# A change to a kernel

A Trainium2 kernel in raw Bass. Each change is traced through the code before it is run; then its result is given, and at the end why.

## The inputs

From the reference program:

~~~python
kernel_name = 'mk_macaron_d2_jaxref_r8_7b9735'
~~~

The reference program's inputs, by name, type and shape:

~~~text
L0_attn_x: float32 [1, 2048, 128]
L0_attn_wq: float32 [128, 128]
L0_attn_bq: float32 [128]
L0_attn_wk: float32 [128, 128]
L0_attn_bk: float32 [128]
L0_attn_wv: float32 [128, 128]
L0_attn_bv: float32 [128]
L0_attn_wo: float32 [128, 128]
L0_attn_bo: float32 [128]
L0_attn_qn_w: float32 [8]
L0_attn_kn_w: float32 [8]
L0_ffn_gate_w: float32 [8, 128]
L0_ffn_gate_b: float32 [8]
L0_ffn_w1: float32 [8, 512, 128]
L0_ffn_b1: float32 [8, 512]
L0_ffn_w2: float32 [8, 128, 512]
L0_ffn_b2: float32 [8, 128]
L1_attn_A_log: float32 [64]
L1_attn_D: float32 [128]
L1_attn_C_re: float32 [128, 64]
L1_attn_C_im: float32 [128, 64]
L1_attn_log_dt: float32 [128]
L1_ffn_norm1_w: float32 [128]
L1_ffn_norm2_w: float32 [128]
L1_ffn_Wq: float32 [128, 128]
L1_ffn_Wdkv: float32 [64, 128]
L1_ffn_Wuk: float32 [128, 64]
L1_ffn_Wuv: float32 [128, 64]
L1_ffn_Wo: float32 [128, 128]
L1_ffn_ln_g: float32 [64]
L1_ffn_ln_b: float32 [64]
L1_ffn_gate_w: float32 [4, 128]
L1_ffn_gate_b: float32 [4]
L1_ffn_W1: float32 [4, 512, 128]
L1_ffn_b1: float32 [4, 512]
L1_ffn_W2: float32 [4, 128, 512]
L1_ffn_b2: float32 [4, 128]
~~~

## The kernel

This version passes the check below. Parts that the changes do not touch are left out, as marked.

~~~python
from contextlib import ExitStack
import concourse.bass as bass
from concourse import mybir
F32 = mybir.dt.float32
BF16 = mybir.dt.bfloat16
U32 = mybir.dt.uint32
ALU = mybir.AluOpType
ACT = mybir.ActivationFunctionType
AX = mybir.AxisListType
P = 128
T = 2048
NT = T // P
D = 128
NH = 16
HD = D // NH
# ... lines 16 to 21 stand in the diff
GT = 4
NG = NT // GT
GW = GT * P
SLOT = 64
K = 256
MASKED = -1e30
# ... lines 28 to 40 left out
def on_all(ap, offset, n):
    return bass.AP(tensor=ap.tensor, offset=offset, ap=[[0, P], [1, n]])
# ... lines 43 to 46 left out
def cols_of(g):
    return slice(GW * g, GW * g + GW)
class Own:
    def __init__(self, sem):
        self.sem, self.n = sem, 0
# ... lines 52 to 54 left out
def build(nc, ins, out, upto=6):
    with ExitStack() as ctx:
        pe, dve, act, pool, sp = nc.tensor, nc.vector, nc.scalar, nc.gpsimd, nc.sync
        def sb(name, shape, dt=F32):
            return ctx.enter_context(nc.sbuf_tensor(name, shape, dt))
        def sem(name):
            return ctx.enter_context(nc.semaphore(name))
        psum = ctx.enter_context(nc.psum_tensor("psum", [P, 8, GW], F32))
        X, Y, ACC = (sb(n, [P, NT, D]) for n in ("X", "Y", "ACC"))
        YT = sb("YT", [P, T])
# ... lines 65 to 73 left out
        w1_0 = big_w[:, 0:NE0 * HID].rearrange("p (e h) -> p e h", e=NE0)
        w2_0 = big_w[:, NE0 * HID:2 * NE0 * HID].rearrange("p (e c d) -> p e c d", e=NE0, c=HC)
        E_far = big_w[:, :].rearrange("p (a x) -> p a x", a=64)
        w4 = sb("w4", [P, 2 * NE1 * HID])
        w1_1 = w4[:, 0:NE1 * HID].rearrange("p (e h) -> p e h", e=NE1)
        w2_1 = w4[:, NE1 * HID:2 * NE1 * HID].rearrange("p (e c d) -> p e c d", e=NE1, c=HC)
        arena = sb("arena", [P, 112 * K])
        def take(start, n, dt=F32):
            part = arena[:, start:start + n]
            return part if dt is F32 else part.bitcast(dt)
        hidden_flat = take(96 * K, 4096)
        sorted_rows = nc.dram_tensor("sorted_rows", (SLOTS, D), F32).ap()
        made_rows = nc.dram_tensor("made_rows", (T + SLOTS, D), F32).ap()
        slot_row = nc.dram_tensor("slot_row", (SLOTS, 1), U32).ap()
        taps = nc.dram_tensor("taps", (D, 2 * P), F32).ap()
# ... lines 89 to 100 left out
        c_pair, logdt_pair, decay = (sb(n, [P, 64]) for n in ("c_pair", "logdt_pair", "decay"))
        alog_col, back_col, neg_back = (sb(n, [P, 1]) for n in ("alog_col", "back_col", "neg_back"))
        logdt_all, alog_all = window_mask[:].rearrange("p k w -> p (k w)"), bo[:, 0:NS]
        toep = take(0, D * P).rearrange("p (m x) -> p m x", m=D)
        b_in = take(64 * K, D * NS).rearrange("p (m n) -> p m n", m=D)
# ... lines 106 to 122 left out
        def leave_stage():
# ... lines 124 to 126 left out
            for e in (pe, dve, act, pool, sp):
# ... lines 128 to 130 left out
        for g in range(NG):
            sp.dma_start(X[:, rows_of(g), :], x_view[:, rows_of(g), :]).then_inc(x_in[g], 16)
# ... lines 133 to 137 left out
        pair_of = lambda r: bass.AP(tensor=ins["logdt_pair"].tensor, offset=64 * r, ap=[[0, 64], [1, 64]])
        const_loads = ((wqkv[:], ins["wqkv"]), (qk_w[:, 0, :], on_all(ins["L0_attn_qn_w"], 0, HD)),
# ... lines 140 to 144 left out
                       (logdt_pair[0:64, :], pair_of(0)), (logdt_pair[64:128, :], pair_of(1)), (alog_col[0:64, :], ins["alog_col"]),
                       (alog_col[64:128, :], ins["alog_col"]), (back_col[:], ins["back_col"]), (w1_1, ins["w1_1"]), (w2_1, ins["w2_1"]))
        for dst, src in const_loads:
            sp.dma_start(dst, src).then_inc(const_in, 16)
        CONST_IN = 16 * len(const_loads)
        def own_pool(instruction):
            instruction.then_inc(pool_step.sem, pool_step.up())
            pool.wait_ge(pool_step.sem, pool_step.n)
        own_pool(pool.memset(ident[:], 0.0))
        own_pool(pool.affine_select(out=ident[:], in_=ident[:], compare_op=ALU.not_equal, fill=1.0, base=0, pattern=[[-1, P]],
                                    channel_multiplier=1))
# ... lines 156 to 174 left out
        sp.wait_ge(dve_step.sem, dve_step.n)
# ... lines 176 to 178 left out
        sp.wait_ge(set_up, SET_UP)
# ... lines 180 to 214 left out
        def turn_rows_pe(f, src, ready, before, gate=None, n_exp=0, calls=0):
# ... lines 216 to 231 left out
        def turn_rows_act(f, scale_col=None):
            for g in range(NG):
                act.wait_ge(fm_turned, NG * f + g + 1)
                src, dst = psum[:, 6 + g % 2, :], YT[:, cols_of(g)]
                if scale_col is None:
                    act.activation(dst, src, ACT.Copy).then_inc(fm_copied, 1)
# ... lines 238 to 305 left out
        def moe_sp(c):
            n_tiles = TILES[c]
            sp.wait_ge(logits_made, NG * (c + 1))
            sp.dma_start(numbers_view, no_token).then_inc(no_token_out, 16)
            if EXPERTS[c] == NE1:
                sp.dma_start(hidden_flat[:, (NE1 - 1) * D:(2 * NE1 - 1) * D], on_all(ins["L1_ffn_b2"], 0, NE1 * D)).then_inc(bias1_in, 16)
                sp.dma_start(YT[:], on_all(ins["L1_ffn_b1"], 0, NE1 * HID)).then_inc(bias1_in, 16)
            sp.wait_ge(rows_out, 256 * (c + 1))
            sp.wait_ge(routed, c + 1)
            for q in range(CHUNKS[c]):
                lo, hi = chunk(c, q)[0], chunk(c, q)[-1] + 1
                dst = ACC[:, lo:hi, :] if hi <= NT else more[:, lo - NT:hi - NT, :]
                sp.dma_start(dst, sorted_view[:, lo:hi, :]).then_inc(tile_in[q], 16)
            sp.wait_ge(numbers_out, 256 * (c + 1))
            sp.dma_start(row_of_slot[:], numbers_view).then_inc(numbers_back, 16)
        def made_back_sp(c):
            for k in range(2):
                sp.wait_ge(rows_made[k], rows_done(c, CHUNKS[c] - 1, k))
            for g in range(NG):
                sp.dma_start(ACC[:, rows_of(g), :], made_view[:, rows_of(g), :]).then_inc(made_in[g], 16)
# ... lines 326 to 343 left out
        def moe_pe(c, w1, w2):
# ... lines 345 to 355 left out
            def layer1(s):
# ... lines 357 to 363 left out
                pe.matmul(psum[:, s % 2, :], xt[s // GT % 2][:, (s % GT) * P:(s % GT + 1) * P],
                          flat1[:, bass.ds(expert[s] * HID, HID)], start=True, stop=True).then_inc(layer1_made, 1)
# ... lines 366 to 387 left out
        def moe_act(c, scale_col, beside=x_kept):
            n_tiles, tb, cb = TILES[c], TILES_BEFORE[c], CHUNKS_BEFORE[c]
            for s in range(n_tiles + 2):
                if s < n_tiles and s % GT == 0:
# ... lines 392 to 395 left out
                    if scale_col is None:
                        act.activation(xt[q % 2][:, 0:n], psum[:, 6, 0:n], ACT.Copy).then_inc(x_copied, 1)
# ... lines 398 to 406 left out
        def moe_dve(c, b1, b2, bias_in, bias_count, beside=x_kept):
# ... lines 408 to 410 left out
            for s in range(n_tiles + 2):
                if s < n_tiles:
# ... lines 413 to 416 left out
                    dve.tensor_tensor(pre[s % 2], psum[:, s % 2, :], b1[:, bass.ds(expert[s] * HID, HID)], ALU.add).then_inc(pre_made, 1)
# ... lines 418 to 430 left out
        def macaron_ffn(c, f, n, x_ready):
            layer_norm(n, x_ready)
            b1, b2 = take(0, NE0 * HID), take(NE0 * HID, NE0 * D)
            act.dma_start(b1, on_all(ins["L0_ffn_b1"], 0, NE0 * HID)).then_inc(bias0_in, 16)
# ... lines 435 to 455 left out
        def windowed_attention(n, f, x_ready):
# ... lines 457 to 459 left out
            split_q = take(65 * K, GT * NH * SLOT // 2, BF16).rearrange("p (n s) -> p n s", s=SLOT)
# ... lines 461 to 465 left out
            rest = take(105 * K, GT * D).rearrange("p (n d) -> p n d", d=HD)
            bqkv = take(107 * K, 3 * D)
            r_norm = small[:, 0, 0:2 * GT * NH]
            heads = lambda t: t.rearrange("p i (h e) -> p (i h) e", e=HD)
            part_of = lambda t, k: t[:, :, k * HD:(k + 1) * HD]
            Q_PARTS, K_PARTS = ((0, 1, 2), (3, 4), (5,)), ((0, 3, 5), (1, 4), (2,))
            def project_sp():
                for k, b in enumerate(("L0_attn_bq", "L0_attn_bk", "L0_attn_bv")):
                    sp.dma_start(bqkv[:, k * D:(k + 1) * D], on_all(ins[b], 0, D)).then_inc(w_bias_in, 16)
                sp.wait_ge(w_values, NT)
                sp.wait_ge(w_part, 6 * NG)
                sp.dma_start(v_prev[W:P, :, :], v_own[0:P - W, :, :]).then_inc(v_shifted, 16)
                sp.dma_start(v_prev[0:W, 1:NT, :], v_own[P - W:P, 0:NT - 1, :]).then_inc(v_shifted, 16)
            def project_pool():
# ... lines 480 to 483 left out
                for g in range(NG):
                    rows = heads(raws[g % 2][:, 1, :, :])
                    pool.wait_ge(w_scaled, g + 1)
                    pool.tensor_tensor(rows, rows, qk_w[:, 1, :].unsqueeze(1).broadcast_to([P, GT * NH, HD]), ALU.mult).then_inc(w_weighed, 1)
                pool.wait_ge(w_part, 6 * NG)
                pool.memset(v_prev[0:W, 0:1, :], 0.0).then_inc(v_padded, 1)
            def project_pe():
# ... lines 491 to 504 left out
                def to_slots(g):
                    pe.wait_ge(w_part, 6 * g + 6)
                    pe.wait_ge(w_copied, 6 * g + 6)
                    for k, src in enumerate((split_q, split_k)):
                        src = src.rearrange("p (i h) s -> p i (h s)", i=GT)
                        for i in range(GT):
                            r = 8 * g + GT * k + i
                            half = psum[:, 4 + r % 2, :].bitcast(BF16).rearrange("p (a t) -> p a t", a=8)
# ... lines 513 to 525 left out
            def project_act():
                def split_copies(g):
                    for k, (dst, parts) in enumerate(((split_q, Q_PARTS), (split_k, K_PARTS))):
                        if g:
                            act.wait_ge(w_rows_turned, 8 * (g - 1) + 4 + 4 * k)
                        for m in range(2):
                            act.wait_ge(w_part, 6 * g + 3 * k + m + 1)
                            for other in parts[m][1:]:
                                act.activation(part_of(dst, other), part_of(dst, parts[m][0]), ACT.Copy).then_inc(w_copied, 1)
                for k in range(NG + 4):
# ... lines 536 to 546 left out
                    if 0 <= k - 1 < NG:
                        act.wait_ge(w_turned, k)
                        act.activation(YT[:, cols_of(k - 1)], psum[:, 6 + (k - 1) % 2, :], ACT.Copy).then_inc(w_yt, 1)
                    if k < NG:
                        ln_rooted(n, k)
                    if 0 <= k - 4:
                        for r in range(8 * (k - 4), 8 * (k - 4) + 8):
# ... lines 554 to 556 left out
                            act.activation(dst, psum[:, 4 + r % 2, :].bitcast(BF16).rearrange("p (a t) -> p a t", a=8),
                                           ACT.Copy).then_inc(w_rows, 1)
            def project_dve():
                def biased(g):
                    raw, both = raws[g % 2], lambda t: t.rearrange("p (k d) -> p k d", k=2)
                    for i in range(GT):
                        m = GT * g + i
                        dve.wait_ge(w_projected, m + 1)
                        dve.tensor_tensor(raw[:, :, i, :], both(psum[:, i, 0:2 * D]), both(bqkv[:, 0:2 * D]), ALU.add).then_inc(w_raw, 1)
# ... lines 566 to 614 left out
            prob = [YT[:, i * NH * 2 * W:(i + 1) * NH * 2 * W].rearrange("p (h w) -> p h w", h=NH) for i in range(2)]
            prob_t = [take((97 + 4 * i) * K, NH * 2 * W).rearrange("p (h w) -> p h w", h=NH) for i in range(2)]
            per_row = lambda k: take((104 + k) * K, NT * NH).rearrange("p (i h) -> p i h", i=NT)
            mx, ln_, rl, th, inv, fit, shift = (per_row(k) for k in range(1, 8))
# ... lines 619 to 651 left out
            def score_dve():
                def masked(m):
# ... lines 654 to 657 left out
                    dve.tensor_tensor(sc, psum[:, b:b + 2, :].rearrange("p k (h w) -> p (k h) w", w=2 * W),
                                      window_mask[:, min(m, 1), :].unsqueeze(1).broadcast_to([P, NH, 2 * W]), ALU.add).then_inc(s_masked, 1)
# ... lines 660 to 670 left out
                def tanh_sum(m):
                    dve.wait_ge(s_tanh, m + 1)
                    dve.tensor_reduce(th[:, m, :], prob[m % 2], AX.X, ALU.add).then_inc(s_summed, 1)
# ... lines 674 to 680 left out
            def score_pool():
                for m in range(NT):
# ... lines 683 to 685 left out
                    pool.tensor_tensor(prob[m % 2], score[m % 3], bcast(rl[:, m, :], 2 * W), ALU.mult).then_inc(s_prob, 1)
            def score_act():
                for m in range(NT + 2):
# ... lines 689 to 691 left out
                    if 1 <= m <= NT:
                        act.wait_ge(s_prob, m)
                        act.activation(prob[(m - 1) % 2], prob[(m - 1) % 2], ACT.Tanh, scale=0.5).then_inc(s_tanh, 1)
                    if m >= 2:
                        act.wait_ge(s_weighed, m - 1)
                        act.activation(ACC[:, m - 2, :], psum[:, 4 + m % 2, 0:D], ACT.Copy).then_inc(s_out, 1)
# ... lines 698 to 702 left out
            def fitness_dve():
                dve.wait_ge(s_summed, NT)
                chain(dve.tensor_scalar(den, th, 0.5 / T, 1.0, ALU.mult, ALU.add))
# ... lines 706 to 708 left out
                chain(dve.tensor_tensor(fit, den, psum[:, 6, 0:NH].unsqueeze(1).broadcast_to([P, NT, NH]), ALU.mult))
# ... lines 710 to 713 left out
                chain(dve.tensor_tensor(shift, mx, fit, ALU.add))
                dve.tensor_tensor(shift, shift, inv, ALU.subtract).then_inc(f_shift, 1)
                dve.wait_ge(f_grown, 1)
                chain(dve.tensor_tensor(ln_, ln_, shift, ALU.mult))
                chain(dve.reciprocal(ln_, ln_))
                chain(dve.tensor_tensor(ln_, ln_, shift, ALU.mult))
# ... lines 720 to 724 left out
            def fitness_act():
# ... lines 726 to 728 left out
                act.activation(shift, shift, ACT.Exp).then_inc(f_grown, 1)
            def fitness_pe():
                pe.wait_ge(f_inv, 1)
                pe.matmul(psum[:, 6, 0:NH], ones[:], sums, start=True, stop=True).then_inc(f_total, 1)
# ... lines 733 to 759 left out
        l_var, l_var_root, l_lat_normed, l_lat_turned, l_lat_t, l_kv_made, l_kv_act, l_kv_dve = (
            sem(n) for n in ("l_var", "l_var_root", "l_lat_normed", "l_lat_turned", "l_lat_t", "l_kv_made", "l_kv_act", "l_kv_dve"))
        l_padded, l_rotated, l_part, l_copied, l_keys_turned, l_keys_act, l_keys_dve = (
            sem(n) for n in ("l_padded", "l_rotated", "l_part", "l_copied", "l_keys_turned", "l_keys_act", "l_keys_dve"))
        q_projected, q_raw, q_split = sem("q_projected"), sem("q_raw"), sem("q_split")
# ... lines 765 to 774 stand in the diff
        TILES_TO = [sum(TILES_OF[:v]) for v in range(UNITS + 1)]
        ITEMS_TO = [4 * n for n in TILES_TO]
        N_ITEMS = ITEMS_TO[UNITS]
        def plan(far):
            places = []
            start = [ITEMS_TO[v + 1] + LEAD for v in range(UNITS)] + [N_ITEMS + LEAD + 4 * TILES_OF[-1]]
            half_at = [start[v] + (start[v + 1] - start[v]) * s / (2 * TILES_OF[v]) for v in range(UNITS) for s in range(2 * TILES_OF[v])]
            half_at += [half_at[-1] + 2 * k for k in range(1, 24)]
            for v in range(UNITS):
# ... lines 784 to 798 stand in the diff
            number = {e: k for ring in (by_act, by_dve) for k, e in enumerate(ring)}
            return events, number, len(by_act), len(by_dve)
        PLANS = (plan(True), plan(False))
# ... lines 802 to 808 stand in the diff
            lat_t = take(68 * K, T)[0:KV, :]
# ... lines 810 to 816 stand in the diff
                def turn_rows(g):
                    if g >= 2:
                        pe.wait_ge(q_raw, 2 * GT * B + g - 1)
                    for k, i in enumerate(group(g)):
                        pe.wait_ge(l_rows, NT * B + i + 1)
                        mm = pe.transpose(psum[:, 6 + g % 2, k * P:(k + 1) * P], ACC[:, i, :], ident[:])
# ... lines 823 to 855 left out
                def turn_keys(g):
# ... lines 857 to 859 left out
                    for i in range(GT):
# ... lines 861 to 864 left out
                        half = psum[:, i, :].bitcast(BF16).rearrange("p (a t) -> p a t", a=8)
                        for a in range(8):
                            mm = pe.transpose(half[:, a, :], rows[:, i, a * P:(a + 1) * P], identb[:])
# ... lines 868 to 882 left out
            def prepare_act():
                def keys_turned(g):
                    for i in (0, 2):
                        act.wait_ge(l_keys_turned, NT * B + GT * g + i + 1)
                        act.activation(keys[:, :, g * GW + i * P:g * GW + (i + 1) * P],
                                       psum[:, i, :].bitcast(BF16).rearrange("p (a t) -> p a t", a=8), ACT.Copy).then_inc(l_keys_act, 1)
                def keys_copies(g):
                    act.wait_ge(l_keys_turned, NT * B + GT * g) if g else act.wait_ge(l_padded, B + 1)
                    for m in range(2):
                        act.wait_ge(l_part, 12 * B + 3 * g + m + 1)
                        for other in K_PARTS[m][1:]:
                            act.activation(part_of(other), part_of(K_PARTS[m][0]), ACT.Copy).then_inc(l_copied, 1)
                def keys_of(g):
# ... lines 896 to 898 left out
                    for i in (0, 2):
                        act.wait_ge(l_kv_made, NT * B + GT * g + i + 1)
                        act.activation(raw[:, i * NH:(i + 1) * NH, :], psum[:, i, 0:D].rearrange("p (h d) -> p h d", h=NH), ACT.Copy)
                        act.activation(values[:, GT * g + i, :, 0:HD], psum[:, i, D:2 * D].rearrange("p (h d) -> p h d", h=NH),
                                       ACT.Copy).then_inc(l_kv_act, 1)
                act.wait_ge(const_in, CONST_IN)
                for k in range(NG + 10):
# ... lines 906 to 915 left out
                    if 0 <= k - 5 < 2 * GT:
                        i = k - 5
                        act.wait_ge(q_projected, 2 * GT * B + i + 1)
                        if i >= GT:
                            act.wait_ge(q_split, NT * B + i - GT + 1)
                        act.activation(early[0][:, i % GT * NH:(i % GT + 1) * NH, :],
                                       psum[:, 6 + i % 2, 0:D].rearrange("p (h d) -> p h d", h=NH), ACT.Copy).then_inc(q_raw, 1)
                    if 0 <= k - 4 < NG:
                        g = k - 4
                        act.wait_ge(l_lat_made, NG * B + g + 1)
                        act.activation(lat[:, rows_of(g), :], psum[:, 4 + g % 2, 0:GT * KV].rearrange("p (i d) -> p i d", i=GT),
                                       ACT.Copy).then_inc(l_lat, 1)
# ... lines 928 to 941 left out
            def prepare_dve():
                def rotated(g):
                    view = lambda t: t.rearrange("p (i h) d -> p i h d", i=GT)
                    table = lambda k, a, b: rope[:, k, rows_of(g), a:b].unsqueeze(2).broadcast_to([P, GT, NH, b - a])
                    s, d, r = view(raw), view(turned), view(rest)
# ... lines 947 to 953 left out
                    dve.tensor_tensor(turned, turned, rest, ALU.add).then_inc(l_rotated, 1)
                def split(g):
# ... lines 956 to 960 left out
                    src = turned
                    for m in range(3):
                        dve.tensor_copy(part_of(K_PARTS[m][0]), src).then_inc(l_part, 1)
                        dve.wait_ge(l_part, 12 * B + 3 * g + m + 1)
                        if m < 2:
                            chain(dve.tensor_tensor(rest, src, part_of(K_PARTS[m][0]), ALU.subtract))
                            src = rest
                def keys_of(g):
# ... lines 969 to 971 left out
                    for i in (1, 3):
                        dve.wait_ge(l_kv_made, NT * B + GT * g + i + 1)
                        dve.tensor_copy(raw[:, i * NH:(i + 1) * NH, :], psum[:, i, 0:D].rearrange("p (h d) -> p h d", h=NH))
                        dve.tensor_copy(values[:, GT * g + i, :, 0:HD],
                                        psum[:, i, D:2 * D].rearrange("p (h d) -> p h d", h=NH)).then_inc(l_kv_dve, 1)
                def keys_turned(g):
                    for i in (1, 3):
                        dve.wait_ge(l_keys_turned, NT * B + GT * g + i + 1)
                        dve.tensor_copy(keys[:, :, g * GW + i * P:g * GW + (i + 1) * P],
# ... lines 981 to 1021 left out
                        ln_rows(n, k - 1)
                    if k < NG:
                        x_ready(k)
                        ln_statistics(n, k)
            def prepare_pool():
                own_pool(pool.memset(split_k[:, :, 48:64], 0.0))
# ... lines 1028 to 1040 stand in the diff
            prepare_pool()
        def split_query(g, i, raw, rest, turned, split_q):
            s, r, d = (t[:, i * NH:(i + 1) * NH, :] for t in (raw, rest, turned))
            sq = split_q[:, i * NH:(i + 1) * NH, :]
            table = lambda k, lo, hi: rope[:, k, GT * g + i, lo:hi].unsqueeze(1).broadcast_to([P, NH, hi - lo])
            own_pool(pool.tensor_tensor(d, s, table(0, 0, HD), ALU.mult))
            own_pool(pool.tensor_tensor(r[:, :, 0:HALF], s[:, :, HALF:HD], table(1, 0, HALF), ALU.mult))
            own_pool(pool.tensor_tensor(r[:, :, HALF:HD], s[:, :, 0:HALF], table(1, HALF, HD), ALU.mult))
            own_pool(pool.tensor_tensor(d, d, r, ALU.add))
            own_pool(pool.memset(sq[:, :, 48:51], 0.0))
            part = d
            for lo, copies in ((0, 3), (3, 2), (5, 1)):
                dst = sq[:, :, lo * HD:(lo + copies) * HD].rearrange("p h (k d) -> p h k d", k=copies)
                part_copy = pool.tensor_copy(dst, part.unsqueeze(2).broadcast_to([P, NH, copies, HD]))
                if lo == 5:
                    part_copy.then_inc(q_split, 1)
                    break
                own_pool(part_copy)
                own_pool(pool.tensor_tensor(r, part, sq[:, :, lo * HD:(lo + 1) * HD], ALU.subtract))
                part = r
        def latent_attention(B, far):
# ... lines 1062 to 1071 stand in the diff
            turned = small[:, 4:8, :].rearrange("p a (n d) -> p (a n) d", d=HD)
# ... lines 1073 to 1081 stand in the diff
            def bank_of(event):
                return 5 + number[event] % 3
            def item(v, m):
                g = ORDER[v][0]
                i, a, c, r = m // (4 * (g + 1)), m // (2 * (g + 1)) % 2, m // 2 % (g + 1), m % 2
                return i, 2 * a + r, c, min(GW, (GT * g + i + 1) * P - c * GW)
            def attention_pe():
                def pair_free(event, after=0):
                    least = max(number[event] - 1, after)
                    if B or least > 0:
                        pe.wait_ge(a_got, act_base + least)
                def bank_free(event):
                    if B or number[event] >= 3:
                        pe.wait_ge(a_max_got, dve_base + number[event] - 2)
                def turn_queries(event):
                    name, v = event
                    g, hq = ORDER[v]
                    half = psum[:, pair_of(event), :].bitcast(BF16).rearrange("p (a t) -> p a t", a=2)
                    if name == "plain":
                        pe.wait_ge(q_split, NT * B + GT * g + GT)
                    else:
                        pe.wait_ge(a_chained, units + v + 1)
# ... lines 1104 to 1110 stand in the diff
                    v, m = event[1]
                    g, hq = ORDER[v]
                    i, hh, c, w = item(v, m)
                    a, rows, b = hh // 2, slice(SLOT * (hh % 2), SLOT * (hh % 2) + SLOT), bank_of(event)
                    if m == 0:
                        pe.wait_ge(a_got, act_base + number["plain", v] + 1)
                    bank_free(event)
                    mm = pe.matmul(psum[:, b, 0:w], plain_q[v % 2][rows, a, i * P:(i + 1) * P],
                                   keys[rows, 2 * hq + a, c * GW:c * GW + w], start=True, stop=c < g)
# ... lines 1120 to 1122 left out
                def score(event):
                    v, j, a = event[1]
                    g, hq = ORDER[v]
                    off, b = P * max(0, j - GT * g), pair_of(event)
                    pair_free(event, number["shift", v] + 1)
                    for r in range(2):
                        rows = slice(SLOT * r, SLOT * r + SLOT)
                        mm = pe.matmul(psum[:, b + r, off:GW], keys[rows, 2 * hq + a, j * P:(j + 1) * P],
                                       shift_q[v % 2][rows, a, off:GW], start=True, stop=(j < GT * g))
# ... lines 1132 to 1134 left out
                    mm.then_inc(a_put, 1)
                def weigh(v, j):
                    g, hq = ORDER[v]
                    off, t = P * max(0, j - GT * g), 2 * (TILES_TO[v] + j)
                    pe.wait_ge(a_got, act_base + number["score", (v, j, 1)] + 1)
                    if j == 0:
                        pe.wait_ge(a_took, units + v)
                    for hh in range(4):
                        mm = pe.matmul(psum[32 * hh:32 * hh + 9, O_BANK, off:GW], values[:, j, 4 * hq + hh, :],
                                       prob[(t + hh // 2) % N_PROB][:, hh % 2, off:GW], start=(j == 0), stop=(j == TILES_OF[v] - 1),
                                       skip_group_check=True)
                    mm.then_inc(a_weighed, 1)
                def turn_out(event):
                    pe.wait_ge(a_took, units + event[1] + 1)
                    bank_free(event)
                    for i in range(GT):
                        mm = pe.transpose(psum[:, bank_of(event), i * P:(i + 1) * P], ot[:, i * P:(i + 1) * P], ident[:])
# ... lines 1152 to 1156 left out
                for event in events:
                    kind, x = event
                    if kind in ("plain", "shift"):
# ... lines 1160 to 1164 left out
                    elif kind == "weigh":
                        weigh(*x)
                    elif kind == "out":
                        turn_out(event)
                    elif kind == "query":
# ... lines 1170 to 1173 left out
                        mm.then_inc(a_put, 1)
                    elif kind == "rows":
                        pe.wait_ge(a_max_got, dve_base + number["out", LAST[x]] + 1)
# ... lines 1177 to 1179 left out
                        mm.then_inc(a_put, 1)
                    elif kind == "project":
                        pe.wait_ge(a_got, act_base + number["rows", x] + 1)
# ... lines 1183 to 1187 left out
                    elif kind == "states":
                        pe.wait_ge(far_scaled, x + 1)
                        pair_free(event)
                        for a in range(16 * x, 16 * x + 16):
                            q, k = a % 4, a // 4 % 4
                            mm = pe.matmul(psum[32 * q:32 * q + 32, pair_of(event), k * P:(k + 1) * P], pairs2[:], E_far[:, a, 1:P + 1],
# ... lines 1194 to 1199 stand in the diff
                    act.activation(alog_col[:], alog_col[:], ACT.Exp).then_inc(pair_made, 1)
                for event in events:
                    kind, x = event
                    if kind in ("score", "plain", "shift", "query", "rows", "states"):
                        act.wait_ge(a_put, act_base + number[event] + 1)
                        bank = psum[:, pair_of(event), :]
                    if kind == "score":
                        v, j, a = x
                        off, t = P * max(0, j - GT * ORDER[v][0]), 2 * (TILES_TO[v] + j) + a
                        if t >= N_PROB:
                            act.wait_ge(a_weighed, tiles + t // 2 - 2)
                        both = psum[:, pair_of(event):pair_of(event) + 2, off:GW]
                        act.activation(prob[t % N_PROB][:, :, off:GW], both, ACT.Exp, scale=INV_SQRT_HD).then_inc(a_got, 1)
                    elif kind in ("plain", "shift"):
                        if kind == "plain" and x >= 2:
                            act.wait_ge(a_max_put, dve_base + number["max", (x - 2, 4 * TILES_OF[x - 2] - 1)] + 1)
                        dst = (plain_q if kind == "plain" else shift_q)[x % 2]
                        act.activation(dst, bank.bitcast(BF16).rearrange("p (a t) -> p a t", a=2), ACT.Copy).then_inc(a_got, 1)
                    elif kind == "query":
                        act.wait_ge(q_split, NT * B + GT * x)
                        act.activation(raw, bank.rearrange("p (n d) -> p n d", d=HD), ACT.Copy).then_inc(a_got, 1)
# ... lines 1221 to 1227 stand in the diff
                            act.wait_ge(a_max_put, dve_base + number["out", x - 1] + 1)
                        act.activation(ot, psum[:, O_BANK, :], ACT.Copy).then_inc(a_took, 1)
                    elif kind == "square":
                        act.wait_ge(a_max_got, dve_base + number["project", x] + 1)
                        for i in group(x):
                            act.activation(ACC[:, i, :], Y[:, i, :], ACT.Square, accum_out=rstd[:, i:i + 1]).then_inc(o_squared, 1)
                    elif kind == "power":
                        if x == 0:
                            act.wait_ge(rates_made, 1)
                        act.activation(E_far[:, x, :], back, ACT.Exp, scale=logdt_pair[:, x:x + 1]).then_inc(far_made, 1)
            def attention_dve():
                dve.wait_ge(l_lat_t, NG * B + NG)
                dve.memset(psum[:, O_BANK, :], 0.0).then_inc(a_cleared, 1)
                for event in events:
                    kind, x = event
                    if kind in ("max", "out", "project"):
                        dve.wait_ge(a_max_put, dve_base + number[event] + 1)
                        bank = psum[:, bank_of(event), :]
                    if kind == "max":
                        v, m = x
                        i, hh, c, w = item(v, m)
                        dve.tensor_reduce(row_max[:, i * 4 + hh, c:c + 1], bank[:, 0:w], AX.X, ALU.max).then_inc(a_max_got, 1)
                        if m == 4 * TILES_OF[v] - 1:
                            dve.wait_ge(a_max_got, dve_base + number[event] + 1)
                            if units + v:
                                dve.wait_ge(a_chained, units + v)
                            dve.tensor_reduce(shift, row_max[:, :, 0:ORDER[v][0] + 1], AX.X, ALU.max, negate=True).then_inc(a_least, 1)
                            dve.wait_ge(a_least, units + v + 1)
                    elif kind == "out":
                        g, hq = ORDER[x]
                        back_ = bank.rearrange("p (i h s) -> p i h s", i=GT, h=4)
                        chain(dve.reciprocal(inv_sum, back_[:, :, :, 8]))
                        dst = ACC[:, rows_of(g), 4 * hq * HD:(4 * hq + 4) * HD].rearrange("p i (h d) -> p i h d", h=4)
                        dve.tensor_tensor(dst, back_[:, :, :, 0:HD], bcast(inv_sum, HD), ALU.mult).then_inc(a_max_got, 1)
                        dve.wait_ge(a_max_got, dve_base + number[event] + 1)
                    elif kind == "project":
                        dst = Y[:, rows_of(x), :]
                        dve.tensor_tensor(dst, bank.rearrange("p (i d) -> p i d", i=GT), dst, ALU.add).then_inc(a_max_got, 1)
# ... lines 1266 to 1272 stand in the diff
                        own_pool(pool.tensor_copy(heads[:, :, :, 48 + k], src))
                        own_pool(pool.tensor_tensor(rem, src, heads[:, :, :, 48 + k], ALU.subtract))
                        src = rem
                    pool.tensor_copy(heads[:, :, :, 50], src).then_inc(a_chained, 1)
# ... lines 1277 to 1285 stand in the diff
                    pool.wait_ge(far_made, 16 * q + 16)
# ... lines 1287 to 1293 stand in the diff
                    pool.tensor_scalar(logdt_pair[:], logdt_pair[:], alog_col[:, 0:1], -1.0, ALU.mult, ALU.mult).then_inc(rates_made, 1)
                    pool.wait_ge(rates_made, 1)
                for v in range(UNITS):
                    chain_shift(v)
                    if v in tiles_after:
# ... lines 1299 to 1317 stand in the diff
            attention_pool()
            if far:
                attention_sp()
            leave_stage()
        def latent_block(B, n, c, f, x_ready, far):
            latent_prepare(B, n, x_ready)
            latent_attention(B, far)
# ... lines 1325 to 1339 left out
            def beside_dve(s):
                if 0 <= s - 3 < NG:
                    g = s - 3
                    dve.scalar_tensor_tensor(out=X[:, rows_of(g), :], in0=Y[:, rows_of(g), :], scalar=0.5, in1=X[:, rows_of(g), :],
                                             op0=ALU.mult, op1=ALU.add).then_inc(dve_step.sem, dve_step.up())
                    dve.wait_ge(dve_step.sem, dve_step.n)
# ... lines 1346 to 1352 stand in the diff
                                      alog_all.unsqueeze(1).broadcast_to([P, STEP, NS]), ALU.mult).then_inc(near_made, 1)
            def toep_in_of(m):
# ... lines 1355 to 1361 stand in the diff
                if far and s == 7:
                    act.wait_ge(rates_in, 32)
                    act.activation(logdt_all, logdt_all, ACT.Exp).then_inc(rates_made, 1)
                    act.activation(alog_all, alog_all, ACT.Exp).then_inc(rates_made, 1)
                    act.wait_ge(neg_made, 1)
                if far and 0 <= s - 9 < D // STEP:
                    part = b_in[:, STEP * (s - 9):STEP * (s - 8), :]
                    act.wait_ge(near_made, s - 8)
                    act.activation(part, part, ACT.Exp, scale=neg_back[:, 0:1]).then_inc(near_exp, 1)
# ... lines 1371 to 1377 stand in the diff
            made_back_sp(c)
            leave_moe(c)
        r_padded, r_decay, r_skip, r_states_in, r_scanned, r_cleared, r_made, r_rows, r_turned, r_added = (
            sem(n) for n in ("r_padded", "r_decay", "r_skip", "r_states_in", "r_scanned", "r_cleared", "r_made", "r_rows", "r_turned", "r_added"))
        C17 = NT + 1
        def state_space(n, x_ready):
            state_in, states, mult = (take(k * K, 64 * C17) for k in (96, 101, 106))
# ... lines 1385 to 1387 left out
            def ssm_pool():
# ... lines 1389 to 1392 left out
                own_pool(pool.tensor_tensor(ACC[:, :, :], Y[:, :, :], skip_d[:].unsqueeze(1).broadcast_to([P, NT, D]), ALU.mult))
                pool.tensor_tensor(X[:, :, :], X[:, :, :], ACC[:, :, :], ALU.add).then_inc(r_skip, 1)
            def ssm_pe():
# ... lines 1396 to 1410 left out
                st3 = v3(states)
# ... lines 1412 to 1431 left out
            def ssm_dve():
# ... lines 1433 to 1436 left out
                dve.tensor_tensor_scan(states, mult, state_in, 0.0, ALU.mult, ALU.add).then_inc(r_scanned, 1)
# ... lines 1438 to 1444 left out
            def ssm_act():
                act.wait_ge(r_skip, 1)
                for k in range(8):
# ... lines 1448 to 1450 left out
                    act.activation(ysb[k % 4], psum[:, k % 4, :].rearrange("p (k x) -> p k x", k=4)[:, :, ::-1], ACT.Copy).then_inc(r_rows, 1)
# ... lines 1452 to 1468 left out
        for g in range(NG):
# ... lines 1470 to 1472 left out
            sp.wait_ge(x_done, g + 1)
            sp.dma_start(out_view[:, rows_of(g), :], X[:, rows_of(g), :]).then_inc(stored, 16)
        sp.wait_ge(stored, 16 * NG)
        sp.wait_ge(const_in, CONST_IN)
# ... lines 1477 to 1479 left out
def kernel(**inputs):
# ... lines 1481 to 1487 left out
    lay("gate0", g["L0_ffn_gate_w"].T)
    lay("gate1", g["L1_ffn_gate_w"].T)
    for k, (w1, b1, w2, ne) in enumerate((("L0_ffn_w1", "L0_ffn_b1", "L0_ffn_w2", NE0), ("L1_ffn_W1", "L1_ffn_b1", "L1_ffn_W2", NE1))):
        lay(f"w1_{k}", g[w1].transpose(2, 0, 1))
        lay(f"w2_{k}", g[w2].reshape(ne, D, HC, P).transpose(3, 0, 2, 1))
    lay("wqkv", np.concatenate([g["L0_attn_wq"], g["L0_attn_wk"], g["L0_attn_wv"]], axis=1))
    lay("wqd", np.concatenate([g["L1_ffn_Wq"].T, g["L1_ffn_Wdkv"].T], axis=1))
    lay("wukv", np.concatenate([g["L1_ffn_Wuk"].T, g["L1_ffn_Wuv"].T], axis=1))
    lay("wo1", g["L1_ffn_Wo"].T)
    lay("norm_w", np.stack([g["L1_ffn_norm1_w"], g["L1_ffn_norm2_w"]], axis=1))
    lay("ln_gb", np.stack([g["L1_ffn_ln_g"], g["L1_ffn_ln_b"]], axis=1))
    lay("c_pair", g["L1_attn_C_re"].reshape(64, 2 * NS).T)
    lay("logdt_pair", g["L1_attn_log_dt"].reshape(64, 2).T)
    lay("alog_col", g["L1_attn_A_log"][:, None])
# ... lines 1502 to 1508 left out
    half = HD // 2
# ... lines 1510 to 1515 left out
    lay("back", np.tile(np.arange(P, -1, -1, dtype=f), (P, 1)))
# ... lines 1517 to 1525 left out
~~~

## The check

Each version is built for the chip and then run in the instruction-level simulator with its race detector on. The run must end, and the outputs must be finite and agree with the reference within bounds. A version can fail by a data race, a semaphore race, a deadlock, NaN or inf, wrong values, a read of memory that it has not written, or a refusal by the build. The simulator fills memory that was never written with NaN and refuses most reads of bytes that still belong to an earlier tile.

## Change 1, to the kernel above

~~~diff
--- before.py
+++ after.py
@@ -16,6 +16,7 @@
 W = 32
 HID = 512
 HC = HID // P
+HB = HID + HC
 NE0, NE1 = 8, 4
 KV = 64
 NS = 64
@@ -765,10 +766,12 @@
         a_put, a_got, a_max_put, a_max_got = (sem(n) for n in ("a_put", "a_got", "a_max_put", "a_max_got"))
         a_least, a_chained, a_weighed, a_took, a_cleared = (sem(n) for n in ("a_least", "a_chained", "a_weighed", "a_took", "a_cleared"))
         o_squared, o_mean, o_root, o_rows = (sem(n) for n in ("o_squared", "o_mean", "o_root", "o_rows"))
+        zero_out = sem("zero_out")
         back_in, rates_in, pair_made, rates_made, far_made, far_scaled, taps_out, toep_in, neg_made, near_made, near_exp = (
             sem(n) for n in ("back_in", "rates_in", "pair_made", "rates_made", "far_made", "far_scaled", "taps_out", "toep_in",
                              "neg_made", "near_made", "near_exp"))
-        ORDER = [(0, 0), (0, 1)] + [(g, hq) for g in (1, 2, 3) for hq in range(4)] + [(0, 2), (0, 3)]
+        HALVES = [[(g, hq) for hq in (k, k + 1)] for k in (0, 2) for g in range(NG)]
+        ORDER = [unit for half in HALVES[:NG] + HALVES[:NG - 1:-1] for unit in half]
         UNITS, LEAD, N_PROB = len(ORDER), 9, 6
         LAST = {g: max(v for v in range(UNITS) if ORDER[v][0] == g) for g in range(NG)}
         TILES_OF = [GT * (g + 1) for g, _ in ORDER]
@@ -784,15 +787,15 @@
                 places += [(ITEMS_TO[v] + m, "max", (v, m)) for m in range(4 * TILES_OF[v])]
                 places += [(ITEMS_TO[v] - 8 if v else -1, "plain", v), (start[v] - 3.1, "shift", v)]
                 places += [(half_at[2 * (TILES_TO[v] + j) + a] - 0.4, "score", (v, j, a)) for j in range(TILES_OF[v]) for a in range(2)]
-                places += [(half_at[2 * (TILES_TO[v] + j) + 3] - 0.3, "weigh", (v, j)) for j in range(TILES_OF[v])]
+                places += [(half_at[2 * (TILES_TO[v] + j) + 3] + 0.6, "weigh", (v, j)) for j in range(TILES_OF[v])]
                 after = half_at[2 * TILES_TO[v + 1]:]
                 places += [(after[2] - 0.2, "take", v), (after[4] - 0.2, "out", v)]
                 if v in LAST.values():
                     places += [(after[6 + 4 * k] - 0.2, name, ORDER[v][0]) for k, name in enumerate(("rows", "project", "square"))]
-            places += [(ITEMS_TO[2] + 0.2, "query", 2), (ITEMS_TO[6] + 12.2, "query", 3)]
+            places += [(0.2, "query", 2), (ITEMS_TO[3] + 24.2, "query", 3)]
             if far:
-                places += [(ITEMS_TO[6] + 20.3 + 3.5 * a, "power", a) for a in range(64)]
-                places += [(ITEMS_TO[11] + 20.2 + 8 * b, "states", b) for b in range(4)]
+                places += [(ITEMS_TO[5] + 4.3 + 3 * a, "power", a) for a in range(64)]
+                places += [(ITEMS_TO[10] + 6.2 + 8 * b, "states", b) for b in range(4)]
             events = [(kind, x) for _, kind, x in sorted(places, key=lambda p: p[0])]
             by_act = [e for e in events if e[0] in ("score", "plain", "shift", "query", "states", "rows")]
             by_dve = [e for e in events if e[0] in ("max", "out", "project")]
@@ -802,7 +805,7 @@
         ACT_BEFORE, DVE_BEFORE = (0, PLANS[0][2]), (0, PLANS[0][3])
         def latent_prepare(B, n, x_ready):
             keys = take(0, 8 * T // 2, BF16).rearrange("p (a t) -> p a t", a=8)
-            split_q = [take((32 + 8 * i) * K, GT * NH * SLOT // 2, BF16).rearrange("p (n s) -> p n s", s=SLOT) for i in range(3)]
+            split_q = [take((32 + 8 * i) * K, GT * NH * SLOT // 2, BF16).rearrange("p (n s) -> p n s", s=SLOT) for i in range(NG)]
             split_k = take(92 * K, GT * NH * SLOT // 2, BF16).rearrange("p (n s) -> p n s", s=SLOT)
             values = take(100 * K, NT * NH * 9).rearrange("p (i h d) -> p i h d", i=NT, h=NH)
             lat = take(64 * K, NT * KV).rearrange("p (i d) -> p i d", i=NT)
@@ -810,7 +813,7 @@
             raw = take(109 * K, GT * D).rearrange("p (n d) -> p n d", d=HD)
             rest = small[:, 0:4, :].rearrange("p a (n d) -> p (a n) d", d=HD)
             turned = small[:, 4:8, :].rearrange("p a (n d) -> p (a n) d", d=HD)
-            early = [take((48 + 2 * k) * K, GT * D).rearrange("p (n d) -> p n d", d=HD) for k in range(3)]
+            early = [take((76 + 2 * k) * K, GT * D).rearrange("p (n d) -> p n d", d=HD) for k in range(3)]
             K_PARTS = ((0, 3, 5), (1, 4), (2,))
             part_of = lambda k: split_k[:, :, k * HD:(k + 1) * HD]
             def prepare_pe():
@@ -1028,13 +1031,14 @@
                 pool.memset(split_k[:, :, 48:51], 1.0)
                 own_pool(pool.memset(values[:, :, :, 8:9], 1.0))
                 pool.memset(split_q[0][:, :, 48:64], 0.0)
+                pool.memset(split_q[2][:, :, 48:64], 0.0)
+                pool.memset(split_q[3][:, :, 48:64], 0.0)
                 pool.memset(split_q[1][:, :, 48:64], 0.0).then_inc(l_padded, 1)
                 pool.wait_ge(l_padded, B + 1)
                 for i in range(2 * GT):
                     pool.wait_ge(q_raw, 2 * GT * B + i + 1)
                     split_query(i // GT, i % GT, *early, split_q[i // GT])
                 pool.wait_ge(q_split, NT * B + 2 * GT)
-                own_pool(pool.memset(split_q[2][:, :, 48:64], 0.0))
             prepare_pe()
             prepare_act()
             prepare_dve()
@@ -1062,10 +1066,9 @@
             events, number, n_act, n_dve = PLANS[B]
             act_base, dve_base, units, tiles = ACT_BEFORE[B], DVE_BEFORE[B], UNITS * B, TILES_TO[UNITS] * B
             keys = take(0, 8 * T // 2, BF16).rearrange("p (a t) -> p a t", a=8)
-            split_q = [take((32 + 8 * i) * K, GT * NH * SLOT // 2, BF16).rearrange("p (n s) -> p n s", s=SLOT) for i in range(3)]
-            split_of = lambda g: split_q[(0, 1, 2, 1)[g]]
-            plain_q, shift_q = ([take((k + 2 * i) * K, 2 * K, BF16).rearrange("p (a t) -> p a t", a=2) for i in range(2)] for k in (56, 60))
-            prob = [take((64 + 4 * i) * K, 2 * GW).rearrange("p (k t) -> p k t", k=2) for i in range(N_PROB)]
+            split_q = [take((32 + 8 * i) * K, GT * NH * SLOT // 2, BF16).rearrange("p (n s) -> p n s", s=SLOT) for i in range(NG)]
+            plain_q, shift_q = ([take((k + 2 * i) * K, 2 * K, BF16).rearrange("p (a t) -> p a t", a=2) for i in range(2)] for k in (64, 68))
+            prob = [take((72 + 4 * i) * K, 2 * GW).rearrange("p (k t) -> p k t", k=2) for i in range(N_PROB)]
             values = take(100 * K, NT * NH * 9).rearrange("p (i h d) -> p i h d", i=NT, h=NH)
             raw = take(109 * K, GT * D).rearrange("p (n d) -> p n d", d=HD)
             rest = small[:, 0:4, :].rearrange("p a (n d) -> p (a n) d", d=HD)
@@ -1073,9 +1076,9 @@
             row_max = take(111 * K, 64).rearrange("p (n c) -> p n c", c=4)
             shift, part_, inv_flat = (take(111 * K + 64 + 16 * k, GT * 4) for k in range(3))
             inv_sum = inv_flat.rearrange("p (i h) -> p i h", i=GT)
-            ot = take(88 * K, GW)
-            back, zero = take(111 * K + 112, P + 1), take(90 * K, P)
-            k_rev = take(92 * K, T).rearrange("p (b x) -> p b x", b=4)
+            ot = take(96 * K, GW)
+            back, zero = take(111 * K + 112, P + 1), take(98 * K, P)
+            k_rev = take(109 * K, GW)
             O_BANK = 4
             def pair_of(event):
                 return 2 * (number[event] % 2)
@@ -1104,7 +1107,7 @@
                     pair_free(event)
                     for a in range(2):
                         for i in range(GT):
-                            pair = split_of(g)[:, i * NH + 4 * hq + 2 * a:i * NH + 4 * hq + 2 * a + 2, :]
+                            pair = split_q[g][:, i * NH + 4 * hq + 2 * a:i * NH + 4 * hq + 2 * a + 2, :]
                             mm = pe.transpose(half[:, a, i * P:(i + 1) * P], pair.rearrange("p h s -> p (h s)"), identb[:])
                     mm.then_inc(a_put, 1)
                 def maximum(event):
@@ -1194,6 +1197,7 @@
                                            start=True, stop=True)
                         mm.then_inc(a_put, 1)
             def attention_act():
+                act.wait_ge(q_split, NT * B + 2 * GT)
                 if far:
                     act.wait_ge(back_in, 16)
                     act.activation(logdt_pair[:], logdt_pair[:], ACT.Exp).then_inc(pair_made, 1)
@@ -1221,7 +1225,10 @@
                     elif kind == "rows":
                         act.activation(YT[:, cols_of(x)], bank, ACT.Copy).then_inc(a_got, 1)
                     elif kind == "states":
-                        act.activation(k_rev[:, x, :], bank, ACT.Copy).then_inc(a_got, 1)
+                        if x:
+                            act.wait_ge(taps_out, 64 * x)
+                        act.wait_ge(q_split, NT * B + NT)
+                        act.activation(k_rev, bank, ACT.Copy).then_inc(a_got, 1)
                     elif kind == "take":
                         act.wait_ge(a_weighed, tiles + TILES_TO[x + 1])
                         if x:
@@ -1266,7 +1273,7 @@
             def attention_pool():
                 def chain_shift(v):
                     g, hq = ORDER[v]
-                    heads = split_of(g).rearrange("p (i h) s -> p i h s", i=GT)[:, :, 4 * hq:4 * hq + 4, :]
+                    heads = split_q[g].rearrange("p (i h) s -> p i h s", i=GT)[:, :, 4 * hq:4 * hq + 4, :]
                     src, rem = (t.rearrange("p (i h) -> p i h", i=GT) for t in (shift, part_))
                     pool.wait_ge(a_least, units + v + 1)
                     for k in range(2):
@@ -1277,9 +1284,7 @@
                     pool.wait_ge(a_chained, units + v + 1)
                 def next_query(g, i):
                     pool.wait_ge(a_got, act_base + number["query", g] + 1)
-                    if g == 3:
-                        pool.wait_ge(a_put, act_base + number["shift", LAST[1]] + 1)
-                    split_query(g, i, raw, rest, turned, split_of(g))
+                    split_query(g, i, raw, rest, turned, split_q[g])
                     pool.wait_ge(q_split, NT * B + GT * g + i + 1)
                 def times_c(q):
                     s = slice(16 * q, 16 * q + 16)
@@ -1287,7 +1292,7 @@
                     own_pool(pool.tensor_copy(decay[:, s], E_far[:, s, 0]))
                     pool.tensor_tensor(E_far[:, s, :], E_far[:, s, :], bcast(c_pair[:, s], P + 1), ALU.mult).then_inc(far_scaled, 1)
                     pool.wait_ge(far_scaled, q + 1)
-                tiles_after = {2: (2, (0, 1)), 3: (2, (2, 3)), 6: (3, (0, 1)), 7: (3, (2, 3))}
+                tiles_after = {0: (2, (0,)), 1: (2, (1,)), 2: (2, (2, 3)), 3: (3, (0, 1)), 4: (3, (2, 3))}
                 if far:
                     pool.wait_ge(pair_made, 2)
                     pool.memset(zero, 0.0)
@@ -1299,19 +1304,22 @@
                         g, of = tiles_after[v]
                         for i in of:
                             next_query(g, i)
-                    if far and v in (8, 10):
-                        times_c(v - 8)
-                        times_c(v - 7)
+                    if far and v in (7, 8):
+                        times_c(2 * v - 14)
+                        times_c(2 * v - 13)
             def attention_sp():
                 sp.dma_start(back, ins["back"]).then_inc(back_in, 16)
                 sp.dma_start(logdt_all, on_all(ins["L1_attn_log_dt"], 0, D)).then_inc(rates_in, 16)
                 sp.dma_start(alog_all, on_all(ins["L1_attn_A_log"], 0, NS)).then_inc(rates_in, 16)
-                sp.wait_ge(a_got, act_base + number["states", 3] + 1)
-                for q in range(4):
-                    sp.dma_start(bass.AP(tensor=taps.tensor, offset=2 * q * 2 * P, ap=[[2 * P, 2], [8 * 2 * P, 16], [1, P]]),
-                                 take(92 * K, T)[32 * q:32 * q + 2, :].rearrange("p (s x) -> p s x", s=16)).then_inc(taps_out, 16)
-                sp.dma_start(taps[:, P:2 * P], zero).then_inc(taps_out, 16)
-                sp.wait_ge(taps_out, 80)
+                sp.wait_ge(rates_made, 1)
+                sp.dma_start(taps[:, P:2 * P], zero).then_inc(zero_out, 16)
+                for b in range(4):
+                    sp.wait_ge(a_got, act_base + number["states", b] + 1)
+                    for q in range(4):
+                        sp.dma_start(bass.AP(tensor=taps.tensor, offset=(2 * q + 32 * b) * 2 * P, ap=[[2 * P, 2], [8 * 2 * P, 4], [1, P]]),
+                                     k_rev[32 * q:32 * q + 2, :].rearrange("p (s x) -> p s x", s=4)).then_inc(taps_out, 16)
+                sp.wait_ge(zero_out, 16)
+                sp.wait_ge(taps_out, 256)
             attention_pe()
             attention_act()
             attention_dve()
@@ -1346,7 +1354,7 @@
                 if far and s == 7:
                     dve.tensor_scalar(neg_back[:], back_col[:], -1.0, None, ALU.mult).then_inc(neg_made, 1)
                     dve.wait_ge(rates_made, 3)
-                    dve.wait_ge(taps_out, 80)
+                    dve.wait_ge(taps_out, 256)
                 if far and 0 <= s - 9 < D // STEP:
                     m = STEP * (s - 9)
                     dve.tensor_tensor(b_in[:, m:m + STEP, :], bcast(logdt_all[:, m:m + STEP], NS),
@@ -1355,7 +1363,8 @@
                 return toep[:, m:m + STEP, :], bass.AP(tensor=taps.tensor, offset=m * 2 * P, ap=[[1, P], [2 * P, STEP], [1, P]])
             def beside_act(s):
                 if far and s == 0:
-                    act.wait_ge(taps_out, 80)
+                    act.wait_ge(taps_out, 256)
+                    act.wait_ge(zero_out, 16)
                     for m in range(STEP, D, 2 * STEP):
                         dst, src = toep_in_of(m)
                         act.dma_start(dst, src).then_inc(toep_in, 16)
@@ -1371,7 +1380,7 @@
             moe_act(c, norm_w[:, 1:2], beside_act)
             moe_dve(c, YT[:], hidden_flat[:, (NE1 - 1) * D:(2 * NE1 - 1) * D], bias1_in, 32 * (B + 1), beside_dve)
             if far:
-                sp.wait_ge(taps_out, 80)
+                sp.wait_ge(taps_out, 256)
                 for m in range(0, D, 2 * STEP):
                     dst, src = toep_in_of(m)
                     sp.dma_start(dst, src).then_inc(toep_in, 16)
~~~

### Trace

1. Hunks in order.
   - `HB = HID + HC` is a new constant, not used in any printed line.
   - `zero_out` is a new semaphore. `ORDER` is rebuilt from `HALVES`.
   - `plan`: weigh moves from -0.3 to +0.6; query, power and states move.
   - `latent_prepare`: `split_q` gets four tiles, and `early` moves to 76K.
   - `prepare_pool`: the pad of `split_q[2]` moves ahead of `l_padded`, and a pad of `[3]` is added there.
   - `latent_attention`: four `split_q`, `plain_q` 64K, `shift_q` 68K, `prob` 72K, `ot` 96K, `zero` 98K, `k_rev` 109K (one bank wide).
   - `attention_act` gains a `q_split` wait; "states" waits on `taps_out` and `q_split`.
   - Pool: `next_query` loses a wait, `tiles_after` is remapped, `times_c` runs after v = 7, 8.
   - SP: the taps are stored in four rounds, so 256 replaces 80; three later waits follow.

2. ORDER. `HALVES[:4]` gives (0,0),(0,1),(1,0),(1,1),(2,0),(2,1),(3,0),(3,1). `HALVES[:3:-1]` gives (3,2),(3,3),(2,2),(2,3),(1,2),(1,3),(0,2),(0,3). UNITS is 16, as before. TILES_OF is 4,4,8,8,12,12,16,16,16,16,12,12,8,8,4,4, and ITEMS_TO is 0,16,32,64,96,144,192,256,320,384,448,496,544,576,608,624,640. LAST is {0:15, 1:13, 2:11, 3:9}. Row groups now finish 3,2,1,0 where they finished 1,2,3,0. The consumers of `o_squared` are left out, so nothing is claimed about them.

3. Can the later weigh deadlock against the probability ring? Half steps run from 4 down to 1 (unit 13: 617 to 633 over 16 halves). With step 1 a weigh of tile j may land after score (j+2, 0), never later. The exp of tile J waits `a_weighed` for tile J-3, and that weigh is listed no later than half 2J-2, ahead of half 2J. The last weigh of a unit sits at after[1]+0.6 and `take` at after[2]-0.2, at least 0.2 later. "out" at after[4] follows. `act.wait_ge(a_weighed, tiles + t // 2 - 2)` is therefore always met.

4. Can the queries stall? "query" 2 is at 0.2, after plain 0. ACT needs `q_split` 8, which the prepare loop supplies. Pool makes tiles 8 to 11 after chains 0, 1 and 2, so `q_split` reaches 12 after item 63. Plain 4 (at 88) and the query 3 copy (88.2) need 12. Chains 3 and 4 give 16 after item 143, and plain 6 at 184 needs 16. No cycle. The dropped wait on `number["shift", LAST[1]]` guarded a shared `split_q[1]`; group 3 now has its own tile at 56K.

5. Powers and states. Powers run from 148.3 to 337.3. `times_c` 0,1 follows chain 7 (item 319) and needs 32 powers, placed by 241; 2,3 follows chain 8 (item 383). States begin at 454.2, and every power precedes them. No stall.

6. `k_rev` and the taps. It covers 109K to 111K, which is `raw`. ACT waits `q_split` 16, so Pool's reads of `raw` are finished. Round b waits `a_got`, issues four DMAs of 16, and ACT waits 64*x before the next overwrite; no later round is in flight, so the partial counts are sound. Matmul a = 16x+4k+q holds channels 32x+8k+2q, which agrees with offset `(2 * q + 32 * b) * 2 * P` and stride 8. The total is 4*4*16 = 256. The `zero` store has its own semaphore and waits `rates_made` 1, which Pool raises after the memset on its own queue.

7. Map in units of K words: keys 0-32, `split_q` 32-64, `plain_q` 64-68, `shift_q` 68-72, `prob` 72-96, `ot` 96-98, `zero` 98-98.5, `values` 100-109, `raw` 109-111. During prepare: `lat` 64-68, `lat_t` 68-76, `early` 76-82, `split_k` 92-100. Each new overlay needs an order.
   - `plain_q`, `shift_q` and `prob[0]` over `lat` and `lat_t`: ACT writes only after `a_put`, raised by PE work issued behind the `lat_t` matmuls. The Trainium skill's TensorE page says matmuls complete in program order, so the readers are finished.
   - `prob[1]` and `prob[2]` over `early`: the new `act.wait_ge(q_split, NT * B + 2 * GT)` closes it.
   - `prob[5]` and `ot` over `split_k`: ACT again, behind PE's later work.

8. `zero` over `split_k` has a different writer, Pool. `split_k` holds 64 rows of 64 bf16; one tile i is 16*64 bf16 = 512 words = 2K, so i = 3 occupies 98K to 100K. `zero` is 128 words from 98K: the first 256 bf16 of tile i = 3, which PE reads in `turn_keys` as a = 0 and 1. What puts that read before `pool.memset(zero, 0.0)`? Formerly `zero` was at 90K, outside `split_k`.

9. Following Pool: the prepare loop waits `q_raw` (from ACT) and `q_split` (its own), then `pool.wait_ge(pair_made, 2)`, then the memset. `pair_made` is raised by two ACT exps that follow `q_split` 8 and `back_in` 16, neither from PE. So Pool learns of PE only through ACT's prepare stream.

10. What ACT learnt: `keys_turned` runs `for i in (0, 2)` and waits `l_keys_turned` up to 12+2+1 = 15 for g = 3. The sixteenth, tile i = 3, is awaited by DVE (`for i in (1, 3)`). `keys_copies(3)` waits only 12. The last query copy waits `q_projected` 8; with its lag of 5 in a loop of NG + 10 it ends at k = 12, and key work seems to end at k = 13. Thus PE's transposes of `rows[:, 3, ...]` for g = 3 have no printed edge to ACT or Pool. There is no `leave_stage` between `prepare_pool()` and `latent_attention`.

11. Could another path order it? DVE's `l_keys_dve` informs PE, and `a_least` reaches Pool only in `chain_shift`, after the memset. ACT's `a_put` waits come after `pair_made`. ACT lines 906-915 and 928-941 are left out; a wait on a sixteenth `l_keys_turned` there would close it, but the printed pattern gives that one to DVE. By the clock the memset probably comes later, since eight split queries take long, so values would likely be right; the order is nevertheless missing.

12. Other places: the pads of `split_q[2]` and `[3]` precede `l_padded` on the same queue, and `early` no longer covers `split_q[2]`. `taps_out` 256 is used consistently in ACT, DVE and SP.

13. Weighing: the schedule, counts and tap addresses hold. The one open access is Pool's write of `zero` at 98K against PE's read of the last `split_k` tile in block 0. Forecast: the detector reports this as a data race. The residual doubt is the omitted ACT lines.

Verdict before the run: it fails with a data race (chance of passing: 27 in 100).

### Result

The version failed with a data race.

~~~text
RaceCondition: Single-core race (core 0)
WRITE(arena) without proper synchronization with prior op READ(arena) which is PE instruction #4114, but this WRITE is only synchronized with PE instructions through #4113.
Prior Instruction I-9776 :  PE Matmult wait:S[l_keys_dve]>=6 out=[dt.bfloat16@psum_set+3072:[[8192, 128], [1, 128]]] in=[dt.bfloat16@identb_set:[[128, 128], [1, 128]], dt.bfloat16@arena_set+50176:[[57344, 128], [1, 128]]] start_tensor_calc=True stop_tensor_calc=True is_transpose=True tile_size=(128, 128) tile_position=(0, 0) 
Current Instruction I-17197 :  PL Memset wait:S[pair_made]>=2 out=[dt.float32@arena_set+25088:[[28672, 128], [1, 128]]] mode=Const constant=0 
~~~

## Trying a fix

Steps 8 to 11 found it: PE #4114 reads bf16 50176, word 25088 = 98K, into bank 3, while Pool's `zero` memset rests on `pair_made` and is ordered only through #4113. Pool needs the sixteenth `l_keys_turned`, which DVE alone awaits in print.

~~~diff
--- before.py
+++ after.py
@@ -1296,4 +1296,5 @@
                 if far:
                     pool.wait_ge(pair_made, 2)
+                    pool.wait_ge(l_keys_turned, NT * B + NT)
                     pool.memset(zero, 0.0)
                     pool.tensor_scalar(logdt_pair[:], logdt_pair[:], alog_col[:, 0:1], -1.0, ALU.mult, ALU.mult).then_inc(rates_made, 1)
~~~

The printed waits count one `l_keys_turned` per key tile, so NT * B + NT means PE finished the last `split_k` tile, and its later increments follow the counted ones. PE already waited for the writers of that tile. No printed key work waits for Pool's memset, so no cycle appears, and no space or other count changes. The remaining risk is a second fault hidden by the first, likely in left-out consumers of the new order. Chance of passing: 82 in 100.

The patched version passed the check.

The run confirms that the wait for NT * B + NT turned key tiles orders the memset; no second fault shows. That PE had waited for the writers of that tile is a guess at left-out lines. The patch cures the fault and keeps the whole change, giving up only an overlap of Pool's block with PE's last key transposes. No other printed place needs it. The patched version was not run on a chip.

## Why change 1 failed

The deciding rule is the Trainium skill's overview page: engines run in parallel and only semaphores order them. A wait that covers fifteen of sixteen tiles says nothing about the last one.

The same block stood in the passing kernel, but `zero` lay at 90K, outside `split_k` (92K to 100K), so the memset needed no order against these transposes.

On a chip an early memset would zero key data before its transpose. Timing likely hides this most of the time; not run.

The trace in hindsight. The forecast was right, for the right cause. Steps 8 to 10 decided it. The bank, which the trace did not name, agrees with `psum[:, i, :]` for i = 3.

Steps 10 and 11 rested on left-out ACT lines ("key work seems to end at k = 13"). The message settles that doubt: no wait there covers #4114. Step 11's guess that the memset comes later by the clock remains not run on a chip. The patched version keeps the order, counts and addresses that steps 2 to 7 cleared, and it passed.

To carry over. When a scratch buffer moves onto bytes that another engine reads in an earlier phase, find a path of semaphore waits, direct or through other engines, from the last of those reads to the new writer. Where two engines split the consumer's completions by index, an edge through one of them can miss the final read.
